# A change to a kernel

A Trainium2 kernel in Tile for eight cores. Each change is traced through the code before it is run; then its result is given, and at the end why.

## The inputs

From the reference program:

~~~python
kernel_name = 'mk_xattn_ffn_d1_seqx_r4_45e52d'
~~~

The reference program's inputs, by name, type and shape, before any split over the cores:

~~~text
x: bfloat16 [16, 112, 1024]
ctx_4096: bfloat16 [16, 375, 1024]
L0_xattn_wq: bfloat16 [1024, 1024]
L0_xattn_wk: bfloat16 [256, 1024]
L0_xattn_wv: bfloat16 [256, 1024]
L0_xattn_wo: bfloat16 [1024, 1024]
L0_xattn_ln_w: bfloat16 [1024]
L0_ffn_weight: bfloat16 [1024, 1024]
L0_ffn_bias: bfloat16 [1024]
L0_ffn_gate_w: bfloat16 [8, 1024]
L0_ffn_in_channel_scale: bfloat16 [8, 1024]
L0_ffn_out_channel_scale: bfloat16 [8, 1024]
~~~

## The kernel

This version passes the check below.

~~~python
import concourse.bass as bass
import concourse.tile as tile
from concourse import mybir
from concourse.masks import make_identity
BF = mybir.dt.bfloat16
F32 = mybir.dt.float32
ACT = mybir.ActivationFunctionType
ALU = mybir.AluOpType
AX = mybir.AxisListType
R8 = ("core_a", "core_b", "hbm")
def input_shard_spec():
    return {
        "x": (R8, None, None),
        "ctx_4096": (R8, None, None),
    }
def kernel(tc, ins, outs):
    nc = tc.nc
    out = outs[0]
    NB, Q, S, D = 2, 112, 375, 1024
    KT, ST = 8, 3
    SK = 125
    SCALE = 1.0 / (32.0 ** 0.5)
    x_d, c_d = ins["x"], ins["ctx_4096"]
    from contextlib import ExitStack
    with ExitStack() as es:
        sb = es.enter_context(tc.sbuf_pool(name="sb", bufs=1))
        wk = es.enter_context(tc.sbuf_pool(name="wk", bufs=2))
        rb_p = es.enter_context(tc.sbuf_pool(name="rb", bufs=1))
        pa = es.enter_context(tc.psum_pool(name="pa", bufs=2))
        ps = es.enter_context(tc.psum_pool(name="ps", bufs=2))
        po_p = es.enter_context(tc.psum_pool(name="po", bufs=2))
        es.enter_context(tc.manual_schedule(engines={mybir.EngineType.PE}))
        early = ExitStack()
        early.enter_context(tc.manual_schedule(engines={mybir.EngineType.PE, mybir.EngineType.Activation}))
        cflat = c_d.rearrange("b s d -> (b s) d")
        SP = 384
        COFF = [0, NB * S - SP]
        CSH = [0, S - (NB * S - SP)]
        cT = [sb.tile([128, KT, SP], BF, name=f"cT{b}") for b in range(NB)]
        wkT = sb.tile([128, KT, 256], BF, name="wkT")
        wvT = sb.tile([128, KT, 256], BF, name="wvT")
        wqN_t = rb_p.tile([128, 2, KT, 512], BF, tag="A", name="wqN")
        wqT_t = rb_p.tile([128, 2, KT, 512], BF, tag="B", name="wqT")
        woT = [sb.tile([128, KT, 512], BF, name=f"woT{h}") for h in range(2)]
        wfT = [sb.tile([128, KT, 512], BF, name=f"wfT{h}") for h in range(2)]
        x_sb = sb.tile([Q, NB, D], BF, name="x_sb")
        lnr = sb.tile([KT, 128], BF, name="lnr")
        gw = sb.tile([8, D], BF, name="gw")
        ics = sb.tile([8, D], BF, name="ics")
        ocs = sb.tile([8, D], BF, name="ocs")
        bias = sb.tile([Q, D], BF, name="bias")
        def ldT(eng, dst, src):
            eng.dma_start_transpose(out=dst, in_=src)
        wq_d, wk_d = ins["L0_xattn_wq"], ins["L0_xattn_wk"]
        ldT(nc.sync, wkT[:, 0:4, :], wk_d[:, 0:512])
        ldT(nc.sync, cT[0][:, 0:4, :], cflat[COFF[0]:COFF[0] + SP, 0:512])
        ldT(nc.sync, wkT[:, 4:8, :], wk_d[:, 512:1024])
        ldT(nc.sync, cT[0][:, 4:8, :], cflat[COFF[0]:COFF[0] + SP, 512:1024])
        nc.sync.dma_start(out=x_sb[:], in_=x_d.rearrange("b q d -> q b d"))
        ldT(nc.sync, wvT[:], ins["L0_xattn_wv"][:, :])
        ldT(nc.sync, wqN_t[:, 0, 0:4, :], wq_d[0:512, 0:512])
        ldT(nc.sync, wqN_t[:, 0, 4:8, :], wq_d[0:512, 512:1024])
        ldT(nc.sync, wqN_t[:, 1], wq_d[512:1024, :])
        ldT(nc.sync, cT[1][:], cflat[COFF[1]:COFF[1] + SP, :])
        for h in range(2):
            ldT(nc.sync, woT[h][:], ins["L0_xattn_wo"][h * 512:(h + 1) * 512, :])
        for h in range(2):
            ldT(nc.sync, wfT[h][:], ins["L0_ffn_weight"][h * 512:(h + 1) * 512, :])
        junk = sb.tile([128, 512], BF, name="junk")
        nc.vector.memset(junk[:], 0.0)
        ones = sb.tile([128, 32], BF, name="ones")
        nc.vector.memset(ones[:], 1.0)
        ident = sb.tile([128, 128], BF, name="ident")
        make_identity(nc, ident[:])
        nc.gpsimd.dma_start(out=lnr[:], in_=ins["L0_xattn_ln_w"].rearrange("(k p) -> k p", p=128))
        for late in (gw, ics, ocs, bias):
            nc.gpsimd.tensor_copy(late[0:1, 0:1], cT[0][0:1, 7, 0:1])
        nc.gpsimd.dma_start(out=gw[:], in_=ins["L0_ffn_gate_w"][:, :])
        nc.gpsimd.dma_start(out=ics[:], in_=ins["L0_ffn_in_channel_scale"][:, :])
        nc.gpsimd.dma_start(out=ocs[:], in_=ins["L0_ffn_out_channel_scale"][:, :])
        nc.gpsimd.dma_start(out=bias[:], in_=ins["L0_ffn_bias"][:].unsqueeze(0).to_broadcast([Q, D]))
        nc.scalar.preload_act_table_set("natural_log_exp_and_others")
        def warm(n, cols=512):
            pw = po_p.tile([128, 512], F32, tag="po")
            for _ in range(n):
                nc.tensor.matmul(pw[:, :cols], lhsT=junk[:, 0:128], rhs=junk[:, :cols], start=True, stop=True)
        kT = sb.tile([128, 2, NB, S], BF, name="kT")
        v_sb = sb.tile([SK, NB * ST, 256], BF, name="v_sb")
        xnT = sb.tile([128, KT, NB, Q], BF, name="xnT")
        qT = sb.tile([128, 2, NB, 4, Q], BF, name="qT")
        attnT = sb.tile([128, NB, 8, Q], BF, name="attnT")
        gwT = sb.tile([128, KT, 8], BF, name="gwT")
        lnwf = sb.tile([128, KT], F32, name="lnwf")
        mine = [sb.tile([Q, D], BF, name=f"mine{b}") for b in range(NB)]
        def kmm(pk, b, gh, ks):
            for k in ks:
                nc.tensor.matmul(pk[:], lhsT=wkT[:, k, gh * 128:(gh + 1) * 128], rhs=cT[b][:, k, CSH[b]:CSH[b] + S],
                                 start=(k == 0), stop=(k == KT - 1))
        def kproj(b, gh):
            pk = pa.tile([128, S], F32, tag="pa")
            kmm(pk, b, gh, range(KT))
            nc.vector.tensor_copy(kT[:, gh, b, :], pk[:])
        def vproj(b, t, eng=None):
            c0 = CSH[b] + t * SK
            pv_ = pa.tile([SK, 256], F32, tag="pa")
            for k in range(KT):
                nc.tensor.matmul(pv_[:], lhsT=cT[b][:, k, c0:c0 + SK], rhs=wvT[:, k, :],
                                 start=(k == 0), stop=(k == KT - 1))
            if eng == "a":
                nc.scalar.copy(v_sb[:, b * ST + t, :], pv_[:])
            else:
                nc.vector.tensor_copy(v_sb[:, b * ST + t, :], pv_[:])
        def mean_rstd(srcs, mul, eps):
            st = wk.tile([Q, 2, 6], F32, tag="st")
            for h in range(2):
                nc.vector.bn_stats(st[:, h, :], srcs[h])
            mv = wk.tile([Q, 2], F32, tag="mv")
            nc.vector.bn_aggr(mv[:], st[:].rearrange("p a b -> p (a b)"))
            rs = wk.tile([Q, 1], F32, tag="rs")
            nc.vector.tensor_scalar(rs[:], mv[:, 1:2], mul, eps, ALU.mult, ALU.add)
            nc.scalar.activation(rs[:], rs[:], ACT.Ln)
            nc.scalar.activation(rs[:], rs[:], ACT.Exp, scale=-0.5)
            return mv, rs
        def xnorm(b):
            mv, rs = mean_rstd([x_sb[:, b, h * 512:(h + 1) * 512] for h in range(2)], 1.0 + 1e-5, 1e-10)
            xn = wk.tile([Q, D], BF, tag="xn")
            nc.vector.tensor_scalar(xn[:], x_sb[:, b, :], mv[:, 0:1], rs[:], ALU.subtract, ALU.mult)
            return xn
        def xtr(b, xn):
            pt = pa.tile([128, KT, 128], BF, tag="pa")
            for k in range(KT):
                nc.tensor.transpose(pt[:, k, :Q], xn[:, k * 128:(k + 1) * 128], ident[:Q, :Q])
            if b == 1:
                nc.scalar.copy(xnT[:, :, b, :], pt[:, :, :Q])
            else:
                nc.vector.tensor_copy(xnT[:, :, b, :], pt[:, :, :Q])
        def permute(gh, k, eng):
            o = wqT_t[:, gh, k, :].rearrange("p (r g d) -> p g r d", r=4, g=4)
            i = wqN_t[:, gh, k, :].rearrange("p (g r d) -> p g r d", r=4, g=4)
            if eng == "a":
                nc.scalar.activation(o, i, ACT.Copy, scale=lnwf[:, k:k + 1])
            else:
                nc.vector.tensor_scalar(o, i, lnwf[:, k:k + 1], None, ALU.mult)
        def qmm(dst, gh, r, ks):
            for k in ks:
                nc.tensor.matmul(dst, lhsT=wqT_t[:, gh, k, r * 128:r * 128 + 128], rhs=xnT[:, k],
                                 start=(k == 0), stop=(k == KT - 1))
        def qproj1(gh, r):
            pq = pa.tile([128, NB, Q], F32, tag="pa")
            qmm(pq[:], gh, r, range(KT))
            nc.vector.tensor_copy(qT[:, gh, :, r, :], pq[:])
        eTs = {}
        def score(b, gh, g2, t):
            if (b, gh) not in eTs:
                eTs[b, gh] = wk.tile([SK, ST, 4, 4, Q], BF, tag="eT", name=f"eT{b}{gh}")
            eT = eTs[b, gh]
            sc = ps.tile([SK, 2, 512], F32, tag="sc", name="sc")
            for g1 in range(2):
                g = g2 * 2 + g1
                pr = slice(g * 32, g * 32 + 32)
                nc.tensor.matmul(sc[:, g1, :4 * Q], lhsT=kT[pr, gh, b, t * SK:(t + 1) * SK],
                                 rhs=qT[pr, gh, b].rearrange("p r q -> p (r q)"), start=True, stop=True)
            nc.scalar.activation(eT[:, t, g2 * 2:g2 * 2 + 2].rearrange("p g r q -> p g (r q)"),
                                 sc[:, :, :4 * Q], ACT.Exp, scale=SCALE)
        def pv(b, gh, g2):
            eT = eTs[b, gh]
            po = po_p.tile([128, 2, 2 * Q], F32, tag="po", name="po")
            for t in range(ST):
                for r in range(4):
                    pr = slice(r * 32, r * 32 + 32)
                    nc.tensor.matmul(po[pr, 1, :], lhsT=ones[:SK, :], rhs=eT[:, t, 2 * g2:2 * g2 + 2, r, :],
                                     start=(t == 0), stop=(t == ST - 1), tile_position=(0, r * 32))
            for g in (2 * g2, 2 * g2 + 1):
                for t in range(ST):
                    for r in range(4):
                        pr = slice(r * 32, r * 32 + 32)
                        vc = (gh * 4 + g) * 32
                        nc.tensor.matmul(po[pr, 0, (g % 2) * Q:(g % 2 + 1) * Q], lhsT=v_sb[:, b * ST + t, vc:vc + 32], rhs=eT[:, t, g, r, :],
                                         start=(t == 0), stop=(t == ST - 1), tile_position=(0, r * 32))
            dT = wk.tile([128, 7, 32], F32, tag="dT", name="dT")
            nc.vector.transpose(dT[:].rearrange("p a b -> p (a b)"), po[:, 1, :])
            rc = wk.tile([128, 7], F32, tag="rc", name="rc")
            nc.vector.reciprocal(rc[:], dT[:, :, 0])
            nc.vector.tensor_copy(dT[:], rc[:].unsqueeze(2).to_broadcast([128, 7, 32]))
            rr = wk.tile([128, 2 * Q], F32, tag="rr", name="rr")
            nc.vector.transpose(rr[:], dT[:].rearrange("p a b -> p (a b)"))
            g0 = gh * 4 + g2 * 2
            nc.vector.tensor_tensor(attnT[:, b, g0:g0 + 2, :].rearrange("p g q -> p (g q)"), po[:, 0, :], rr[:], ALU.mult)
        def sign_act(h, k, n):
            nc.scalar.activation(wfT[h][:, k:k + n, :], wfT[h][:, k:k + n, :], ACT.Sign)
        def gates():
            pt = pa.tile([128, KT, 8], BF, tag="pa", name="pt")
            for k in range(KT):
                nc.tensor.transpose(pt[:, k, :], gw[:, k * 128:(k + 1) * 128], ident[:8, :8])
            nc.vector.tensor_copy(gwT[:], pt[:])
        def omm(pp, b, h, ts):
            for t in ts:
                nc.tensor.matmul(pp[:], lhsT=attnT[:, b, t, :], rhs=woT[h][:, t, :],
                                 start=(t == 0), stop=(t == KT - 1))
        def oadd(pp, x1, b, h):
            hs = slice(h * 512, h * 512 + 512)
            nc.vector.tensor_tensor(x1[:, hs], pp[:], x_sb[:, b, hs], ALU.add)
        def new_x1(b):
            return wk.tile([Q, D], F32, tag="x1", name=f"x1_{b}")
        def new_pp():
            return pa.tile([Q, 512], F32, tag="pa", name="pp")
        st = [dict() for _ in range(NB)]
        def ffn_ln(b, x1):
            d = st[b]
            d["x1b"] = wk.tile([Q, D], F32, tag="x1b", name="x1b")
            mv, rs = mean_rstd([x1[:, h * 512:(h + 1) * 512] for h in range(2)], 1.0, 1e-5)
            xf = wk.tile([Q, D], BF, tag="xf", name="xf")
            nc.vector.tensor_scalar(xf[:], x1[:], mv[:, 0:1], rs[:], ALU.subtract, ALU.mult)
            nc.gpsimd.tensor_tensor(d["x1b"][:], x1[:], bias[:], ALU.add)
            d["xf"] = xf
        def ffn_tr(b):
            d = st[b]
            pt = pa.tile([128, KT, 128], BF, tag="pa", name="pt")
            for k in range(KT):
                nc.tensor.transpose(pt[:, k, :Q], d["xf"][:, k * 128:(k + 1) * 128], ident[:Q, :Q])
            d["xfT"] = wk.tile([128, KT, Q], BF, tag="xfT", name="xfT")
            nc.vector.tensor_copy(d["xfT"][:], pt[:, :, :Q])
        def ffn_gate(b):
            d = st[b]
            pl = po_p.tile([Q, 8], F32, tag="po", name="pl")
            for k in range(KT):
                nc.tensor.matmul(pl[:], lhsT=d["xfT"][:, k, :], rhs=gwT[:, k, :], start=(k == 0), stop=(k == KT - 1))
            nm = wk.tile([Q, 1], F32, tag="nm", name="nm")
            nc.vector.tensor_reduce(nm[:], pl[:], AX.X, ALU.max, negate=True)
            rt = wk.tile([Q, 8], F32, tag="rt", name="rt")
            sm = wk.tile([Q, 1], F32, tag="sm", name="sm")
            nc.scalar.activation(rt[:], pl[:], ACT.Exp, bias=nm[:], accum_out=sm[:])
            nc.vector.reciprocal(sm[:], sm[:])
            d["rb"] = wk.tile([Q, 8], BF, tag="rb", name="rb")
            nc.vector.tensor_scalar(d["rb"][:], rt[:], sm[:], None, ALU.mult)
        def ffn_rt(b):
            d = st[b]
            pt = po_p.tile([8, Q], BF, tag="po", name="ptr")
            nc.tensor.transpose(pt[:], d["rb"][:], ident[:Q, :Q])
            d["rT"] = wk.tile([8, Q], BF, tag="rT", name="rT")
            nc.vector.tensor_copy(d["rT"][:], pt[:])
        def ffn_scale(b):
            d = st[b]
            d["gT"] = wk.tile([128, KT, Q], BF, tag="gT", name="gT")
            pi = ps.tile([128, 2, 512], F32, tag="sc", name="pi")
            for h in range(2):
                for k in range(4):
                    kk = h * 4 + k
                    nc.tensor.matmul(pi[:, h, k * Q:(k + 1) * Q], lhsT=ics[:, kk * 128:(kk + 1) * 128], rhs=d["rT"][:], start=True, stop=True)
                nc.vector.tensor_tensor(d["gT"][:, h * 4:h * 4 + 4, :].rearrange("p k q -> p (k q)"), pi[:, h, :4 * Q],
                                        d["xfT"][:, h * 4:h * 4 + 4, :].rearrange("p k q -> p (k q)"), ALU.mult)
            pz = ps.tile([Q, 2, 512], F32, tag="sc", name="pz")
            for h in range(2):
                nc.tensor.matmul(pz[:, h, :], lhsT=d["rT"][:], rhs=ocs[:, h * 512:(h + 1) * 512], start=True, stop=True)
            d["osc"] = wk.tile([Q, 2, 512], F32, tag="osc", name="osc")
            nc.scalar.copy(d["osc"][:], pz[:])
        def ffn_mm(b, h, ks=range(KT)):
            d = st[b]
            hs = slice(h * 512, h * 512 + 512)
            if ks[0] == 0:
                d["py"] = pa.tile([Q, 512], F32, tag="pa", name="py")
            py = d["py"]
            for k in ks:
                nc.tensor.matmul(py[:], lhsT=d["gT"][:, k, :], rhs=wfT[h][:, k, :], start=(k == 0), stop=(k == KT - 1))
            if ks[-1] != KT - 1:
                return
            ym = wk.tile([Q, 512], F32, tag="ym", name="ym")
            nc.vector.tensor_tensor(ym[:], py[:], d["osc"][:, h, :], ALU.mult)
            nc.vector.tensor_tensor(mine[b][:, hs], ym[:], d["x1b"][:, hs], ALU.add)
        every = [None, None]
        ov = out.rearrange("(r b) q d -> b q r d", b=NB)
        def gather(b):
            every[b] = rb_p.tile([Q, 8, D], BF, tag="AB"[b], name=f"every{b}")
            with tc.collective(replica_groups=[list(range(8))], shared_outs=[every[b][:]], sems=1) as cc:
                (recv,) = cc.sems
                inc = cc.remote_dma_broadcast_einops(every[b][:], mine[b][:], remote_sem=recv, repeat="R p f -> S p R f")
                cc.wait_inc(recv, inc, acquire=[every[b][:]])
            nc.sync.dma_start(out=ov[b], in_=every[b][:])
        warm(8)
        pks = [pa.tile([128, S], F32, tag="pa", name=f"pk{gh}") for gh in range(2)]
        for gh in range(2):
            kmm(pks[gh], 0, gh, range(0, 4))
        warm(6)
        for gh in range(2):
            kmm(pks[gh], 0, gh, range(4, 8))
            nc.vector.tensor_copy(kT[:, gh, 0, :], pks[gh][:])
        pt = po_p.tile([128, KT], BF, tag="po", name="ptl")
        nc.tensor.transpose(pt[:], lnr[:], ident[:KT, :KT])
        nc.vector.tensor_copy(lnwf[:], pt[:])
        gates()
        warm(8)
        xn0 = xnorm(0)
        xn1 = xnorm(1)
        for t in range(ST):
            vproj(0, t, "a" if t == 2 else None)
        xtr(0, xn0)
        xtr(1, xn1)
        warm(2)
        for k in range(KT):
            permute(0, k, "vvvvvava"[k])
        pqs = [ps.tile([128, 2, 512], F32, tag="sc", name=f"pq{i}") for i in range(2)]
        for k in range(KT):
            for r in range(4):
                qmm(pqs[r // 2][:, r % 2, :NB * Q], 0, r, [k])
        for i in range(2):
            o = qT[:, 0, :, 2 * i:2 * i + 2, :].rearrange("p b r q -> p r b q")
            i_ = pqs[i][:, :, :NB * Q].rearrange("p r (b q) -> p r b q", b=NB)
            if i == 0:
                nc.vector.tensor_copy(o, i_)
            else:
                nc.scalar.copy(o, i_)
        for k in range(KT):
            permute(1, k, "v")
        x1s = [None, None]
        def o0(h):
            def f():
                if h == 0:
                    x1s[0] = new_x1(0)
                pp = new_pp()
                omm(pp, 0, h, range(KT))
                oadd(pp, x1s[0], 0, h)
            return f
        L = lambda f, *a: (lambda: f(*a))
        fills = {
            1: [L(qproj1, 1, 0)], 2: [L(qproj1, 1, 1)], 3: [L(qproj1, 1, 2)], 4: [L(qproj1, 1, 3)],
            5: [], 6: [L(pv, 0, 0, 0)], 7: [L(pv, 0, 0, 1)], 8: [L(kproj, 1, 0)],
            9: [], 10: [L(kproj, 1, 1)], 11: [], 12: [L(vproj, 1, 0)], 13: [L(pv, 0, 1, 0)], 14: [L(vproj, 1, 1)],
            15: [L(pv, 0, 1, 1)], 16: [L(vproj, 1, 2), L(sign_act, 0, 0, 2)], 17: [],
            18: [L(pv, 1, 0, 0), L(sign_act, 0, 2, 2)], 19: [L(pv, 1, 0, 1)], 20: [o0(0), L(sign_act, 0, 4, 2)],
            21: [], 22: [o0(1), L(sign_act, 0, 6, 2)],
        }
        n = 0
        for (b, gh) in ((0, 0), (0, 1), (1, 0), (1, 1)):
            for g2 in range(2):
                for t in range(ST):
                    score(b, gh, g2, t)
                    for f in fills.get(n, []):
                        f()
                    n += 1
        early.close()
        ffn_ln(0, x1s[0])
        for k in range(0, KT, 2):
            sign_act(1, k, 2)
        pv(1, 1, 0)
        pv(1, 1, 1)
        ffn_tr(0)
        x1 = new_x1(1)
        pps = [new_pp(), new_pp()]
        omm(pps[0], 1, 0, range(0, 6))
        ffn_gate(0)
        omm(pps[1], 1, 1, range(0, 6))
        ffn_rt(0)
        for h in range(2):
            omm(pps[h], 1, h, range(6, 8))
            oadd(pps[h], x1, 1, h)
        ffn_scale(0)
        ffn_ln(1, x1)
        ffn_mm(0, 0)
        ffn_tr(1)
        ffn_mm(0, 1, range(0, 4))
        ffn_gate(1)
        ffn_mm(0, 1, range(4, 8))
        gather(0)
        ffn_rt(1)
        warm(3)
        ffn_scale(1)
        ffn_mm(1, 0)
        ffn_mm(1, 1)
        gather(1)
~~~

## The check

Each version is built for the chip and then run in the instruction-level simulator with its race detector on. The run must end, and the outputs must be finite and agree with the reference within bounds. A version can fail by a data race, a semaphore race, a deadlock, NaN or inf, wrong values, a read of memory that it has not written, or a refusal by the build. The simulator fills memory that was never written with NaN and refuses most reads of bytes that still belong to an earlier tile. Tile gives a tile its slot at its first write; tiles of one tag take their slots in the order in which the code first writes them, while other ready work may be reordered; a deadlock over slots is found when the kernel is built.

## Change 1, to the kernel above

~~~diff
--- before.py
+++ after.py
@@ -27,8 +27,7 @@
         wk = es.enter_context(tc.sbuf_pool(name="wk", bufs=2))
         rb_p = es.enter_context(tc.sbuf_pool(name="rb", bufs=1))
         pa = es.enter_context(tc.psum_pool(name="pa", bufs=2))
-        ps = es.enter_context(tc.psum_pool(name="ps", bufs=2))
-        po_p = es.enter_context(tc.psum_pool(name="po", bufs=2))
+        ps = es.enter_context(tc.psum_pool(name="ps", bufs=3))
         es.enter_context(tc.manual_schedule(engines={mybir.EngineType.PE}))
         early = ExitStack()
         early.enter_context(tc.manual_schedule(engines={mybir.EngineType.PE, mybir.EngineType.Activation}))
@@ -81,7 +80,7 @@
         nc.gpsimd.dma_start(out=bias[:], in_=ins["L0_ffn_bias"][:].unsqueeze(0).to_broadcast([Q, D]))
         nc.scalar.preload_act_table_set("natural_log_exp_and_others")
         def warm(n, cols=512):
-            pw = po_p.tile([128, 512], F32, tag="po")
+            pw = pa.tile([128, 512], F32, tag="pa")
             for _ in range(n):
                 nc.tensor.matmul(pw[:, :cols], lhsT=junk[:, 0:128], rhs=junk[:, :cols], start=True, stop=True)
         kT = sb.tile([128, 2, NB, S], BF, name="kT")
@@ -150,21 +149,21 @@
             qmm(pq[:], gh, r, range(KT))
             nc.vector.tensor_copy(qT[:, gh, :, r, :], pq[:])
         eTs = {}
-        def score(b, gh, g2, t):
+        def score(b, gh, t):
             if (b, gh) not in eTs:
                 eTs[b, gh] = wk.tile([SK, ST, 4, 4, Q], BF, tag="eT", name=f"eT{b}{gh}")
             eT = eTs[b, gh]
-            sc = ps.tile([SK, 2, 512], F32, tag="sc", name="sc")
-            for g1 in range(2):
-                g = g2 * 2 + g1
+            scs = [ps.tile([SK, 2, 512], F32, tag="sc", name="sc") for _ in range(2)]
+            for g in range(4):
                 pr = slice(g * 32, g * 32 + 32)
-                nc.tensor.matmul(sc[:, g1, :4 * Q], lhsT=kT[pr, gh, b, t * SK:(t + 1) * SK],
+                nc.tensor.matmul(scs[g // 2][:, g % 2, :4 * Q], lhsT=kT[pr, gh, b, t * SK:(t + 1) * SK],
                                  rhs=qT[pr, gh, b].rearrange("p r q -> p (r q)"), start=True, stop=True)
-            nc.scalar.activation(eT[:, t, g2 * 2:g2 * 2 + 2].rearrange("p g r q -> p g (r q)"),
-                                 sc[:, :, :4 * Q], ACT.Exp, scale=SCALE)
+            for g2 in range(2):
+                nc.scalar.activation(eT[:, t, g2 * 2:g2 * 2 + 2].rearrange("p g r q -> p g (r q)"),
+                                     scs[g2][:, :, :4 * Q], ACT.Exp, scale=SCALE)
         def pv(b, gh, g2):
             eT = eTs[b, gh]
-            po = po_p.tile([128, 2, 2 * Q], F32, tag="po", name="po")
+            po = pa.tile([128, 2, 2 * Q], F32, tag="pa", name="po")
             for t in range(ST):
                 for r in range(4):
                     pr = slice(r * 32, r * 32 + 32)
@@ -186,8 +185,12 @@
             nc.vector.transpose(rr[:], dT[:].rearrange("p a b -> p (a b)"))
             g0 = gh * 4 + g2 * 2
             nc.vector.tensor_tensor(attnT[:, b, g0:g0 + 2, :].rearrange("p g q -> p (g q)"), po[:, 0, :], rr[:], ALU.mult)
-        def sign_act(h, k, n):
-            nc.scalar.activation(wfT[h][:, k:k + n, :], wfT[h][:, k:k + n, :], ACT.Sign)
+        def sign(h, k, n):
+            w = wfT[h][:, k:k + n, :]
+            ng = wk.tile([128, n, 512], BF, tag="ng", name="ng")
+            nc.vector.tensor_scalar(ng[:], w, 0.0, None, ALU.is_lt)
+            nc.vector.tensor_scalar(w, w, 0.0, None, ALU.is_gt)
+            nc.vector.tensor_tensor(w, w, ng[:], ALU.subtract)
         def gates():
             pt = pa.tile([128, KT, 8], BF, tag="pa", name="pt")
             for k in range(KT):
@@ -222,7 +225,7 @@
             nc.vector.tensor_copy(d["xfT"][:], pt[:, :, :Q])
         def ffn_gate(b):
             d = st[b]
-            pl = po_p.tile([Q, 8], F32, tag="po", name="pl")
+            pl = pa.tile([Q, 8], F32, tag="pa", name="pl")
             for k in range(KT):
                 nc.tensor.matmul(pl[:], lhsT=d["xfT"][:, k, :], rhs=gwT[:, k, :], start=(k == 0), stop=(k == KT - 1))
             nm = wk.tile([Q, 1], F32, tag="nm", name="nm")
@@ -235,7 +238,7 @@
             nc.vector.tensor_scalar(d["rb"][:], rt[:], sm[:], None, ALU.mult)
         def ffn_rt(b):
             d = st[b]
-            pt = po_p.tile([8, Q], BF, tag="po", name="ptr")
+            pt = pa.tile([8, Q], BF, tag="pa", name="ptr")
             nc.tensor.transpose(pt[:], d["rb"][:], ident[:Q, :Q])
             d["rT"] = wk.tile([8, Q], BF, tag="rT", name="rT")
             nc.vector.tensor_copy(d["rT"][:], pt[:])
@@ -284,17 +287,17 @@
         for gh in range(2):
             kmm(pks[gh], 0, gh, range(4, 8))
             nc.vector.tensor_copy(kT[:, gh, 0, :], pks[gh][:])
-        pt = po_p.tile([128, KT], BF, tag="po", name="ptl")
+        pt = pa.tile([128, KT], BF, tag="pa", name="ptl")
         nc.tensor.transpose(pt[:], lnr[:], ident[:KT, :KT])
         nc.vector.tensor_copy(lnwf[:], pt[:])
-        gates()
-        warm(8)
         xn0 = xnorm(0)
         xn1 = xnorm(1)
-        for t in range(ST):
-            vproj(0, t, "a" if t == 2 else None)
+        warm(6)
+        for t in range(2):
+            vproj(0, t)
         xtr(0, xn0)
         xtr(1, xn1)
+        gates()
         warm(2)
         for k in range(KT):
             permute(0, k, "vvvvvava"[k])
@@ -322,25 +325,22 @@
             return f
         L = lambda f, *a: (lambda: f(*a))
         fills = {
-            1: [L(qproj1, 1, 0)], 2: [L(qproj1, 1, 1)], 3: [L(qproj1, 1, 2)], 4: [L(qproj1, 1, 3)],
-            5: [], 6: [L(pv, 0, 0, 0)], 7: [L(pv, 0, 0, 1)], 8: [L(kproj, 1, 0)],
-            9: [], 10: [L(kproj, 1, 1)], 11: [], 12: [L(vproj, 1, 0)], 13: [L(pv, 0, 1, 0)], 14: [L(vproj, 1, 1)],
-            15: [L(pv, 0, 1, 1)], 16: [L(vproj, 1, 2), L(sign_act, 0, 0, 2)], 17: [],
-            18: [L(pv, 1, 0, 0), L(sign_act, 0, 2, 2)], 19: [L(pv, 1, 0, 1)], 20: [o0(0), L(sign_act, 0, 4, 2)],
-            21: [], 22: [o0(1), L(sign_act, 0, 6, 2)],
+            0: [L(vproj, 0, 2)],
+            1: [L(qproj1, 1, 0), L(qproj1, 1, 1)], 2: [L(qproj1, 1, 2), L(qproj1, 1, 3)],
+            3: [L(pv, 0, 0, 0), L(pv, 0, 0, 1)], 4: [L(kproj, 1, 0)], 5: [L(kproj, 1, 1)],
+            6: [L(vproj, 1, 0)], 7: [L(pv, 0, 1, 0), L(pv, 0, 1, 1)], 8: [L(vproj, 1, 1)],
+            9: [o0(0)], 10: [o0(1)], 11: [L(vproj, 1, 2), L(pv, 1, 0, 0)],
         }
-        n = 0
-        for (b, gh) in ((0, 0), (0, 1), (1, 0), (1, 1)):
-            for g2 in range(2):
-                for t in range(ST):
-                    score(b, gh, g2, t)
-                    for f in fills.get(n, []):
-                        f()
-                    n += 1
+        for n in range(12):
+            score(n // 6, (n // 3) % 2, n % 3)
+            for f in fills.get(n, []):
+                f()
         early.close()
         ffn_ln(0, x1s[0])
-        for k in range(0, KT, 2):
-            sign_act(1, k, 2)
+        for h in range(2):
+            for k in range(0, KT, 2):
+                sign(h, k, 2)
+        pv(1, 0, 1)
         pv(1, 1, 0)
         pv(1, 1, 1)
         ffn_tr(0)
~~~

### Trace

1. The diff, hunk by hunk.
 - Pools: `po_p` (PSUM, 2 slots) is removed and `ps` goes from 2 to 3 slots. `pa` stays at `bufs=2`.
 - `warm`: `pw` moves from tag "po" to `pa` tag "pa".
 - `score`: takes `(b, gh, t)`, writes two "sc" tiles with four matmuls, then issues two Exp activations.
 - `pv`: `po` moves to tag "pa".
 - `sign_act` becomes `sign`: three Vector instructions and a new `wk` tag "ng", [128, 2, 512] BF.
 - `ffn_gate`, `ffn_rt`: `pl` and `ptr` move to tag "pa".
 - Prologue: `ptl` moves to "pa"; `gates()` goes behind `xtr`; `warm(8)` becomes `warm(6)` and moves; only two `vproj(0, t)` remain there.
 - Fills: renumbered for 12 score steps; `vproj(0, 2)` goes to fill 0; signs move after `early.close()`; `pv(1, 0, 1)` is added after them.

2. PSUM space. A "pa" tile is at most one bank: `[128, 512] F32` is 2048 bytes, `[128, KT, 128] BF` is 2048, `po` is 2 * 224 * 4 = 1792. That makes 2 banks. An "sc" tile is 2 * 512 * 4 = 4096 bytes, two banks, times three is 6. The total of 8 equals the 8 banks the Trainium skill's PSUM page gives. Space closes.

3. SBUF growth. "ng" is 2 * 512 * 2 = 2048 bytes times two slots, 4 KiB. The `sb` and `rb` tiles come to about 121,000 bytes and `wk` with "ng" to about 74,000, against roughly 208 KiB usable. Space closes here too.

4. Slots of tag "pa" at the start of the PE stream. Everything on PE is under `tc.manual_schedule(engines={mybir.EngineType.PE})`, entered on `es`, so PE keeps the written order throughout. The prologue lines, unchanged by the diff, read:
 `warm(8)`, then `pks = [pa.tile([128, S], F32, tag="pa", ...) for gh in range(2)]`, then `kmm(pks[gh], 0, gh, range(0, 4))` for both, then `warm(6)`, then `kmm(pks[gh], 0, gh, range(4, 8))` with `nc.vector.tensor_copy(kT[:, gh, 0, :], pks[gh][:])`.
 By hand, with slots 0 and 1:
 - `warm(8)`: `pw` is first written, slot 0. Its last access is its eighth matmul.
 - `kmm(pks[0], ..., range(0, 4))`: first write, slot 1.
 - `kmm(pks[1], ..., range(0, 4))`: first write; slot 0 is free once the eight warm matmuls are done, so `pks[1]` takes slot 0.
 - `warm(6)`: a new `pw` of tag "pa" is first written. Both slots are held.

5. Question: can either holder be released before that `warm(6)` write? `pks[0]` is released after all its accessors, and these include matmuls k = 4..7 and the Vector copy into `kT`. The k = 4..7 matmuls stand behind `warm(6)` on PE. The same holds for `pks[1]`. So the first matmul of `warm(6)` waits for a slot, the slot waits for `kmm(pks[0], 0, 0, range(4, 8))`, and that waits on PE behind `warm(6)`. This is a cycle over slots. In the code before the change `pw` had its own tag "po", so only the two `pks` sat in "pa" and no third tile was wanted there.

6. Could the cycle be broken by another order? Moving the k = 4..7 matmuls in front of `warm(6)` would do it, but the manual schedule of PE rules out any other order of PE than the one printed. Nor can `pw` share a live slot, since the two `pks` still hold partial sums. The suspicion of step 4 stands: a deadlock that the build finds.

7. The tail, for the same pattern. `pps = [new_pp(), new_pp()]` are "pa" tiles.
 - `omm(pps[0], 1, 0, range(0, 6))` writes `pps[0]`: one slot.
 - `ffn_gate(0)` writes `pl`: second slot, released by its reduce and its Exp.
 - `omm(pps[1], 1, 1, range(0, 6))` takes that slot.
 - `ffn_rt(0)` writes `ptr` in "pa": a third live tile. `pps[0]` is released only after `omm(pps[h], 1, h, range(6, 8))`, which stands behind `ffn_rt(0)` on PE, and `oadd` on Vector, which waits for those matmuls.
 A second cycle of the same kind stands here, with `pl` and `ptr` both brought over from "po".

8. Other "pa" sites. `ffn_mm(0, 1, range(0, 4))` holds `py` over `ffn_gate(1)`: `py` plus `pl` is two tiles, so this one fits. In the fills each of `qproj1`, `kproj`, `vproj`, `pv` and `o0` finishes its tile's matmuls before the next one starts, and the evacuation is on Vector or, in `xtr(1)`, on Activation; no cycle there.

9. `score` against collisions. Four row tiles at partitions 0, 32, 64, 96 may run at once; the PSUM page says different row tiles may not write one bank together. `scs[g // 2][:, g % 2, :4 * Q]` gives g = 0..3 four separate banks (448 fp32 = 1792 bytes each). Three slots cover two live tiles. `pqs` takes two slots before and is released by the copies to `qT`. No fault.

10. Renumbered fills. With `score(n // 6, (n // 3) % 2, n % 3)`, n = 0..2 is (0, 0), 3..5 (0, 1), 6..8 (1, 0), 9..11 (1, 1).
 - `qproj1(1, r)` runs at n = 1 and 2, before n = 3 reads `qT` with gh = 1.
 - `kproj(1, 0)` at 4 precedes n = 6 and `kproj(1, 1)` at 5 precedes n = 9.
 - `vproj(0, 2)` at 0 precedes `pv(0, 0, ...)` at 3; `vproj(1, 2)` stands first in fill 11, before `pv(1, 0, 0)`.
 - "eT" has two slots: (1, 0) at n = 6 needs (0, 0) done by `pv` at 3; (1, 1) at n = 9 needs (0, 1), done at 7.
 - `o0(0)` at 9 needs all eight `attnT` groups of b = 0, written by 7.
 Each read has its writer before it.

11. `sign`. `ng` = (w < 0); then w becomes (w > 0) in place; then w - ng gives 1, 0 or -1, exact in BF. All are SBUF operands of Vector starting at partition 0. All eight calls are before `ffn_mm(0, 0)`. This is legal and gives the same values as `ACT.Sign`.

12. Weighing. The first fault met is the `warm(6)` between the two halves of `kmm` on `pks`: three live tiles for two "pa" slots with PE in written order, certain on every schedule. The second, at `ffn_rt(0)`, would be met later. The race, value and space questions close. The forecast is that the build stops with a deadlock over the slots of "pa".

Verdict before the run: it deadlocks (chance of passing: 3 in 100).

### Result

The version deadlocked.

~~~text
concourse.bass_interp.DeadlockException: Deadlock detected!
Tile pw_190 (needed by I-191, InstMatmult from kernel.py::85) is waiting for a slot of tag 'pa' of pool 'pa' (bufs=2); all of that tag's slots are held by pk0_180, pk1_181.
Tile every0_1106 (needed by I-1108, InstRemoteDMABroadcastHostgenTriggerAnt from kernel.py::277) is waiting for a slot of tag 'A' of pool 'rb' (bufs=1); all of that tag's slots are held by wqN_117.
If the tiles on a line above must be live at the same time, raise bufs= for their tag or give some of them another tag.
Core 0, ins I-192, InstMatmult from kernel.py::85 deadlocked waiting for instruction I-191, InstMatmult from kernel.py::85 to start in instruction I-192
Core 0, ins I-193, InstMatmult from kernel.py::85 deadlocked waiting for instruction I-192, InstMatmult from kernel.py::85 to start in instruction I-193
Core 0, ins I-197, InstMatmult from kernel.py::96 deadlocked waiting for instruction I-196, InstMatmult from kernel.py::85 to start in instruction I-197
Core 0, ins I-198, InstMatmult from kernel.py::96 deadlocked waiting for instruction I-197, InstMatmult from kernel.py::96 to start in instruction I-198
Core 0, ins I-199, InstMatmult from kernel.py::96 deadlocked waiting for instruction I-198, InstMatmult from kernel.py::96 to start in instruction I-199
Core 0, ins I-201, InstTensorCopy from kernel.py::289 deadlocked waiting for instruction I-200, InstMatmult from kernel.py:
~~~

## Trying a fix

Steps 4 and 5 found this fault: pw_190 is the `pw` of `warm(6)`, its first matmul I-191 waits, and pk0_180 and pk1_181 hold both "pa" slots. Step 7 names the same slip for `ptr`. Both tiles can borrow a slot of "sc", idle at those points.

~~~diff
--- before.py
+++ after.py
@@ -81,5 +81,5 @@
         nc.scalar.preload_act_table_set("natural_log_exp_and_others")
         def warm(n, cols=512):
-            pw = pa.tile([128, 512], F32, tag="pa")
+            pw = ps.tile([128, 512], F32, tag="sc")
             for _ in range(n):
                 nc.tensor.matmul(pw[:, :cols], lhsT=junk[:, 0:128], rhs=junk[:, :cols], start=True, stop=True)
@@ -239,5 +239,5 @@
         def ffn_rt(b):
             d = st[b]
-            pt = pa.tile([8, Q], BF, tag="pa", name="ptr")
+            pt = ps.tile([8, Q], BF, tag="sc", name="ptr")
             nc.tensor.transpose(pt[:], d["rb"][:], ident[:Q, :Q])
             d["rT"] = wk.tile([8, Q], BF, tag="rT", name="rT")
~~~

Only `pks` then hold "pa" around `warm(6)`, and in the tail `pps[1]` follows `pl` while `ptr` sits in "sc". Both new tiles are smaller than an "sc" slot, so PSUM stays at 8 banks. No "sc" holder needs a PE instruction behind the borrowed tile: earlier ones are released by copies, products or Exps, and an earlier `pw` by its own matmuls. A second fault hidden by the first remains the risk, but the renumbered fills recount cleanly. Chance of passing: 88 in 100.

The patched version passed the check.

The pass confirms both edits together: no slot cycle is left, and the regrouped `score`, the new fills and `sign` meet the check; the patched version was not run on a chip. The patch cures the fault and keeps the change. It gives up keeping "sc" free of warm-up and routing tiles. The `ptr` hunk was not tested alone. Issuing `ffn_rt(0)` behind the last `omm` and `oadd` loop would be another place for that mend.

## Why change 1 failed

The deciding rule, whose first half stands under "The check" and which the message bears out: a tile takes its slot at its first write and holds it until its accessors are done. On an engine kept in written order, a request therefore cannot be met by holders whose last accessors stand behind it. Before the change, `pw` and `ptr` had the separate pool `po_p`, so they asked for no slot that `pks` or `pps` held. The line about tag 'A' is likely a consequence: the `permute` reads of `wqN` come after the stalled matmuls.

On a chip. The build stops while the instructions are being ordered, so no program exists and nothing reaches a chip.

The trace in hindsight. Right outcome by the right cause; steps 4 and 5 decide it and hold. Step 7 named a second cycle at `ffn_rt(0)`. The message does not show it, and no run tested it alone; the patched version removes it by giving `ptr` an "sc" slot. The conclusions of steps 9 to 11, on the score order, fills and `sign`, are supported by the pass of the patched version, which leaves those lines as they were.

To carry over. When tiles are moved into another tag, take each new tile whose first write is on an engine kept in written order, and list which tiles of that tag hold a slot there and still have an access that stands behind that write on this engine or waits for one that does; if such tiles fill `bufs`, the build deadlocks.
